# A change to a kernel

A Trainium2 kernel in raw Bass. Each change is traced through the code before it is run; then its result is given, and at the end why.

## The inputs

From the reference program:

~~~python
kernel_name = 'mk_sandwich_d1_jaxref_r8_d6efd1'
_drawn_inputs = setup_inputs
def setup_inputs(seed: int=0):
    np.random.seed(seed)
    _w = jnp.asarray
    def _L0_attn_setup():
        import jax, jax.numpy as jnp
        import numpy as np
        K_FACTOR = 0.5
        key = jax.random.key(seed)
        k1, k2, k3, k4 = jax.random.split(key, 4)
        B, S, H, I = (1, 256, 512, 1376)
        x = jax.random.normal(k1, (B, S, H), dtype=jnp.float32)
        w_gate = jax.random.normal(k2, (I, H), dtype=jnp.float32) * 0.02
        w_up = jax.random.normal(k3, (I, H), dtype=jnp.float32) * 0.02
        w_down = jax.random.normal(k4, (H, I), dtype=jnp.float32) * 0.02
        return {'x': x, 'w_gate': w_gate, 'w_up': w_up, 'w_down': w_down}
    _L0_attn_in = _L0_attn_setup()
    def _L0_ffn_setup():
        import jax, jax.numpy as jnp
        import numpy as np
        D = 512
        F = 1376
        B, S = (4, 256)
        key = jax.random.key(seed)
        k_x, k_g, k_u, k_d = jax.random.split(key, 4)
        scale = 0.02
        return {'x': jax.random.normal(k_x, (B, S, D), dtype=jnp.float32), 'W_gate': jax.random.normal(k_g, (F, D), dtype=jnp.float32) * scale, 'W_up': jax.random.normal(k_u, (F, D), dtype=jnp.float32) * scale, 'W_down': jax.random.normal(k_d, (D, F), dtype=jnp.float32) * scale}
    _L0_ffn_in = _L0_ffn_setup()
    _d = {'L0_attn_x': _L0_attn_in['x'], 'L0_attn_w_gate': _L0_attn_in['w_gate'], 'L0_attn_w_up': _L0_attn_in['w_up'], 'L0_attn_w_down': _L0_attn_in['w_down'], 'L0_ffn_W_gate': _L0_ffn_in['W_gate'], 'L0_ffn_W_up': _L0_ffn_in['W_up'], 'L0_ffn_W_down': _L0_ffn_in['W_down']}
    _x0 = _d['L0_attn_x']
    _d['L0_attn_x'] = jax.random.normal(jax.random.fold_in(jax.random.key(seed), 1), (4, 512, 512), dtype=_x0.dtype)
    del _x0
    return _d
def setup_inputs(seed=0):
    import zlib
    import numpy as np
    out = dict(_drawn_inputs(seed))
    spreads = {}
    factors = {}
    for name, (base, spread) in spreads.items():
        noise = np.random.default_rng([zlib.crc32(name.encode()), seed]).standard_normal(out[name].shape)
        drawn = base * np.exp(spread * noise) if base else spread * noise
        out[name] = jnp.asarray(drawn.astype(out[name].dtype))
    for name, factor in factors.items():
        out[name] = (out[name] * factor).astype(out[name].dtype)
    return out
~~~

## The kernel

This version passes the check below.

~~~python
import numpy as np
import concourse.bass as bass
from concourse import mybir
from contextlib import ExitStack
F32 = mybir.dt.float32
F32R = mybir.dt.float32r
BF16 = mybir.dt.bfloat16
I32 = mybir.dt.int32
ALU = mybir.AluOpType
ACT = mybir.ActivationFunctionType
AX = mybir.AxisListType
P = 128
class Tile:
    def __init__(self, i, m, c):
        self.i, self.m, self.c = i, m, c
    def __add__(self, n):
        return Tile(self.i, self.m + n.m, self.c + n.c) if isinstance(n, Tile) else Tile(self.i, self.m, self.c + n)
    def __sub__(self, n):
        return Tile(self.i, self.m, self.c - n)
    def __mul__(self, n):
        return Tile(self.i, self.m * n, self.c * n)
    __radd__, __rmul__ = __add__, __mul__
def at(n):
    return n.i * n.m + n.c if isinstance(n, Tile) else n
def sandwich(nc, x, w_gate, w_up, w_down, W_gate, W_up, W_down, out):
    B, S, H = x.shape
    I = w_gate.shape[0]
    TOK = B * S
    TILES = TOK // P
    KC = H // P
    JC = -(-I // P)
    LASTJ = I - (JC - 1) * P
    IP = JC * P
    CW = [460, 460, 456]
    CO = [0, 460, 920]
    TG = [(0, 4), (4, 4), (8, 3)]
    assert sum(CW) == I and H == 512 and TOK % (2 * P) == 0 and I == 1376
    EPS = 1e-5
    K = I // 2
    WINDOW = 8
    AIM = K + (WINDOW - 1) / 2
    GUESS, DENSITY = 0.79, 0.63
    GAIN = [1.0, 1.0, 0.7, 0.5, 0.7]
    STEPS = len(GAIN)
    xf = x.rearrange("b s h -> (b s) h")
    of = out.rearrange("b s h -> (b s) h")
    x1 = nc.dram_tensor("x1_scratch", (TOK, H), F32, kind="Internal").ap()
    weights = [(w_gate, w_up, w_down), (W_gate, W_up, W_down)]
    ctx = ExitStack()
    with ctx:
        def sb(name, shape, dt=F32):
            return ctx.enter_context(nc.sbuf_tensor(name, shape, dt))
        def sem(name):
            return ctx.enter_context(nc.semaphore(name))
        gu_hi = [sb(n, [P, KC, I], F32R) for n in ("gate_hi", "up_hi")]
        gu_lo = [sb(n, [P, KC, I], F32R) for n in ("gate_lo", "up_lo")]
        down_hi = sb("down_hi", [P, JC, H], F32R)
        down_lo = sb("down_lo", [P, JC, H], F32R)
        NSTAGE = 7
        stage = sb("stage", [P, NSTAGE, H])
        ident = sb("ident", [P, P])
        xin = sb("xin", [P, 2, H])
        xres = sb("xres", [P, 2, H])
        xT_hi = [sb(f"xT_hi{i}", [P, KC, P], F32R) for i in range(2)]
        xT_lo = [sb(f"xT_lo{i}", [P, KC, P], F32R) for i in range(2)]
        absv = sb("absv", [P, 2, I])
        prod = sb("prod", [P, 2, IP])
        below = sb("below", [P, I])
        junk = sb("junk", [P, I], BF16)
        hT_hi = sb("hT_hi", [P, JC, P], F32R)
        hT_lo = sb("hT_lo", [P, JC, P], F32R)
        xstat = sb("xstat", [P, 6])
        xmv = sb("xmv", [P, 2])
        xrstd = sb("xrstd", [P, 2])
        ystat = sb("ystat", [P, 6])
        ymv = sb("ymv", [P, 2])
        yrstd = sb("yrstd", [P, 2])
        ybias = sb("ybias", [P, 1])
        half = sb("half", [P, 1])
        asum = sb("asum", [P, 2])
        gains = sb("gains", [P, STEPS])
        unit = sb("unit", [P, STEPS])
        thr = sb("thr", [P, 2])
        sgn = sb("sgn", [P, 2])
        err = sb("err", [P, 1])
        ymean = sb("ymean", [P, 1])
        move = sb("move", [P, 1])
        delta = sb("delta", [P, 1])
        rank = sb("rank", [P, 1])
        tied = sb("tied", [P, 1])
        top = sb("top", [P, 8])
        iota = sb("iota", [P, 2, 8])
        pick = sb("pick", [P, 2, 8])
        kth = sb("kth", [P, 1])
        nxt = sb("nxt", [P, 1])
        flag = sb("flag", [P, 32])
        flagT = sb("flagT", [P, 32])
        flagq = sb("flagq", [P, 4])
        anyflag = sb("anyflag", [P, 1], I32)
        ebit = sb("ebit", [P, 1])
        ecnt = sb("ecnt", [P, 1])
        eadd = sb("eadd", [P, 1], I32)
        ecand = sb("ecand", [P, 1], I32)
        eth = sb("eth", [P, 1], I32)
        gu_ps = [ctx.enter_context(nc.psum_tensor(f"gu_ps{i}", [P, 512], F32)) for i in range(4)]
        tr_ps = [ctx.enter_context(nc.psum_tensor(f"tr_ps{i}", [P, 4, P], F32)) for i in range(3)]
        y_ps = ctx.enter_context(nc.psum_tensor("y_ps", [P, H], F32))
        stage_in = [sem(f"stage_in{i}") for i in range(NSTAGE)]
        w_tr, whi_done, wlo_done = sem("w_tr"), sem("whi_done"), sem("wlo_done")
        x_in = [sem(f"x_in{i}") for i in range(2)]
        xres_in = [sem(f"xres_in{i}") for i in range(2)]
        stored = [sem(f"stored{i}") for i in range(2)]
        consts = sem("consts")
        g_done, u_done, x_tr, h_tr, y_done = map(sem, ("g_done", "u_done", "x_tr", "h_tr", "y_done"))
        silu_done, xhi_done, hhi_done, ynorm_done, counted = map(
            sem, ("silu_done", "xhi_done", "hhi_done", "ynorm_done", "counted"))
        a_done, p_done, xn_done, xlo_done, hlo_done, res_done = map(
            sem, ("a_done", "p_done", "xn_done", "xlo_done", "hlo_done", "res_done"))
        xst, xag, yst, yag = map(sem, ("xst", "xag", "yst", "yag"))
        below_done, top_done, rank_done, pick_done, flag_done, flagT_done, any_done, h_done = map(
            sem, ("below_done", "top_done", "rank_done", "pick_done", "flag_done", "flagT_done",
                  "any_done", "h_done"))
        xr_done, yr_done, thr_done, pool_step = map(sem, ("xr_done", "yr_done", "thr_done", "pool_step"))
        exact = sem("exact")
        passed = sem("passed")
        block = ctx.enter_context(nc.Block())
        T2 = 2 * TILES
        PREP = {
            "pe": {0: {"G0": (11, 14), "G1": (14, 17), "G2": (17, 20), "X": (20, 22), "U1": (22, 25),
                       "U2": (25, 28), "N": (28, 31), "end": (31, 33)},
                   15: {"D1": (33, 36), "D2": (36, 39), "end": (39, 44)},
                   16: {"G0": (44, 47), "G1": (47, 50), "G2": (50, 53), "X": (53, 55)},
                   17: {"G1": (55, 58), "G2": (58, 61), "U0": (61, 64), "U1": (64, 66)}},
            "act": {0: {"G0": (11, 14), "G1": (14, 17), "G2": (17, 20), "X": (20, 22), "C0": (22, 24),
                        "C1": (24, 26), "C2": (26, 28), "C3": (28, 30), "C4": (30, 32), "C5": (32, 33)},
                    15: {"C3": (33, 35), "C4": (35, 37), "C5": (37, 39), "end": (39, 44)},
                    16: {"G0": (44, 47), "G1": (47, 50), "G2": (50, 53), "X": (53, 55)},
                    17: {"G1": (55, 58), "G2": (58, 61), "H": (61, 66)}},
            "dve": {0: {"X": (11, 14), "A": (14, 22), "U1": (22, 24), "U2": (24, 26), "end": (26, 33)},
                    15: {"end": (33, 44)},
                    16: {"X": (44, 47), "A": (47, 55)},
                    17: {"X": (55, 58), "A": (58, 61), "U0": (61, 64), "U1": (64, 66)}},
        }
        def prepare(engine, chunk, j, place):
            if isinstance(j, int):
                for w in range(*PREP[engine].get(j, {}).get(place, (0, 0))):
                    chunk(w)
        def pipeline(eng, step):
            for b in range(2):
                j0 = b * TILES
                step(j0, 0, b, prev=b - 1 if b else None, next_=b)
                step(j0 + 1, 1, b, prev=b, next_=b)
                step(j0 + 2, 0, b, prev=b, next_=b)
                with eng.Fori(0, (TILES - 4) // 2) as i:
                    j = Tile(i, 2, j0 + 3)
                    step(j, 1, b, prev=b, next_=b)
                    step(j + 1, 0, b, prev=b, next_=b)
                step(j0 + TILES - 1, 1, b, prev=b, next_=b + 1 if b == 0 else None)
            step(T2, 0, None, prev=1, next_=None)
        def weight_chunk(w):
            b, n = divmod(w, 3 * JC)
            m, c = divmod(n, JC)
            return b, m, c, P if c < JC - 1 else LASTJ
        @block.sync
        def _(sp):
            def rows(t, j, b):
                return t[bass.ds(at((j - b * TILES) * P), P), :]
            def load_x(j, par, b):
                if not isinstance(j, int) or j >= 2:
                    sp.wait_ge(x_tr, at(j - 1))
                if b == 1:
                    sp.wait_ge(stored[par], at((j - TILES - par) * 8 + 16))
                sp.dma_start(xin[:, par, :], rows(xf if b == 0 else x1, j, b)).then_inc(x_in[par], 16)
            def load_w(w):
                b, m, c, size = weight_chunk(w)
                slot = w % NSTAGE
                if w >= NSTAGE:
                    sp.wait_ge(w_tr, w - NSTAGE + 1)
                if m < 2:
                    src, dst = weights[b][m][c * P:c * P + size, :], stage[0:size, slot, :]
                else:
                    src = weights[b][2][:, c * P:c * P + size].rearrange("(r p) q -> p r q", p=P)
                    dst = stage[:, slot, :].rearrange("p (r q) -> p r q", q=P)[:, :, 0:size]
                sp.dma_start(dst, src).then_inc(stage_in[slot], 16)
            def store(j, par, b):
                sp.wait_ge(res_done, at(j + 1))
                sp.dma_start(rows(x1 if b == 0 else of, j, b), xres[:, par, :]).then_inc(stored[par], 16)
            def load_res(j, par, b):
                if not isinstance(j, int) or j >= 2:
                    sp.wait_ge(stored[par], at((j - par) * 8))
                sp.dma_start(xres[:, par, :], rows(xf if b == 0 else x1, j, b)).then_inc(xres_in[par], 16)
            def step(j, par, b, prev, next_, ahead=True):
                if next_ is not None and ahead:
                    load_x(j + 1, 1 - par, next_)
                if not isinstance(j, int):
                    store(j - 2, par, b)
                elif j >= 2:
                    store(j - 2, par, (j - 2) // TILES)
                if prev is not None:
                    load_res(j - 1, 1 - par, prev)
            load_x(0, 0, 0)
            load_x(1, 1, 0)
            for w in range(3 * JC):
                load_w(w)
            step(1, 1, 0, 0, 0)
            step(2, 0, 0, 0, 0)
            with sp.Fori(0, (TILES - 4) // 2) as i:
                j = Tile(i, 2, 3)
                step(j, 1, 0, 0, 0)
                step(j + 1, 0, 0, 0, 0)
            load_x(TILES, 0, 1)
            load_x(TILES + 1, 1, 1)
            step(TILES - 1, 1, 0, 0, 1, ahead=False)
            for w in range(3 * JC, 5 * JC):
                load_w(w)
            step(TILES, 0, 1, 0, 1, ahead=False)
            load_x(TILES + 2, 0, 1)
            for w in range(5 * JC, 6 * JC):
                load_w(w)
            step(TILES + 1, 1, 1, 1, 1, ahead=False)
            step(TILES + 2, 0, 1, 1, 1)
            with sp.Fori(0, (TILES - 4) // 2) as i:
                j = Tile(i, 2, TILES + 3)
                step(j, 1, 1, 1, 1)
                step(j + 1, 0, 1, 1, 1)
            step(T2 - 1, 1, 1, 1, None)
            step(T2, 0, 1, 1, None)
            store(T2 - 1, 1, 1)
            for i in range(2):
                sp.wait_ge(stored[i], 16 * TILES)
        @block.tensor
        def _(pe):
            sent = {"x": 0, "h": 0, "w": 0}
            def transpose_weights(w):
                b, m, c, size = weight_chunk(w)
                slot = w % NSTAGE
                pe.wait_ge(stage_in[slot], 16 * (w // NSTAGE + 1))
                if w >= 3:
                    pe.wait_ge(wlo_done, w - 2)
                pe.wait_ge(xlo_done, sent["x"])
                if sent["h"]:
                    pe.wait_ge(hlo_done, 3 * sent["h"])
                for r in range(KC):
                    if m < 2:
                        last = nc.tensor.transpose(tr_ps[w % 3][:, r, 0:size],
                                                   stage[0:size, slot, r * P:(r + 1) * P],
                                                   ident[0:size, 0:size])
                    else:
                        last = nc.tensor.transpose(tr_ps[w % 3][0:size, r, :],
                                                   stage[:, slot, r * P:r * P + size], ident[:, :])
                last.then_inc(w_tr, 1)
                sent["w"] = w + 1
            def matrix_ready(count):
                pe.wait_ge(wlo_done, count * JC)
            def transpose_x(j, par, wait_h):
                pe.wait_ge(xn_done, at(j + 1))
                if isinstance(j, int) and sent["w"]:
                    pe.wait_ge(wlo_done, sent["w"])
                if wait_h is not None:
                    pe.wait_ge(hlo_done, at(wait_h))
                for c in range(KC):
                    last = nc.tensor.transpose(tr_ps[0][:, c, :], xin[:, par, c * P:(c + 1) * P], ident[:, :])
                last.then_inc(x_tr, 1)
                if isinstance(j, int):
                    sent["x"] = j + 1
            def product(j, par, m, n):
                q = (3 * m + n) + 2 * par
                bank = gu_ps[q % 4]
                first = isinstance(j, int) and j == 0
                if (m, n) == (0, 0) and not first:
                    pe.wait_ge(silu_done, at(3 * j))
                elif m == 0 and not first:
                    pe.wait_ge(p_done, at(3 * j - 3 + n))
                elif (m, n) == (1, 0) and not first:
                    pe.wait_ge(p_done, at(3 * j))
                elif m == 1 and n > 0:
                    pe.wait_ge(silu_done, at(3 * j + n))
                cols = slice(CO[n], CO[n] + CW[n])
                for c in range(KC):
                    for i, (xt, w) in enumerate(((xT_hi, gu_lo), (xT_lo, gu_hi), (xT_hi, gu_hi))):
                        last = nc.tensor.matmul(bank[:, 0:CW[n]], xt[par][:, c, :], w[m][:, c, cols],
                                                start=(c == 0 and i == 0), stop=(c == KC - 1 and i == 2))
                last.then_inc((g_done, u_done)[m], 1)
            def transpose_h(j, par, blk):
                if isinstance(j, int):
                    pe.wait_ge(wlo_done, sent["w"])
                if blk == 0:
                    pe.wait_ge(h_done, at(j + 1))
                else:
                    pe.wait_ge(p_done, at(3 * j + 3))
                for g, (c0, cn) in enumerate(TG):
                    for c in range(cn):
                        last = nc.tensor.transpose(tr_ps[g][:, c, :],
                                                   prod[:, par, (c0 + c) * P:(c0 + c + 1) * P], ident[:, :])
                    last.then_inc(h_tr, 1)
                if isinstance(j, int):
                    sent["h"] = j + 1
            def down(j):
                if not isinstance(j, int) or j >= 1:
                    pe.wait_ge(res_done, at(j))
                if isinstance(j, int) and j % TILES == 0:
                    matrix_ready(3 * (j // TILES + 1))
                for g, (c0, cn) in enumerate(TG):
                    prepare("pe", transpose_weights, j + 1, f"D{g}")
                    pe.wait_ge(hlo_done, at(3 * j + g + 1))
                    for c in range(c0, c0 + cn):
                        k = P if c < JC - 1 else LASTJ
                        for i, (h, w) in enumerate(((hT_hi, down_lo), (hT_lo, down_hi), (hT_hi, down_hi))):
                            last = nc.tensor.matmul(y_ps[:, :], h[0:k, c, :], w[0:k, c, :],
                                                    start=(c == 0 and i == 0),
                                                    stop=(c == JC - 1 and i == 2))
                last.then_inc(y_done, 1)
            def step(j, par, b, prev, next_):
                static = isinstance(j, int)
                def weights_at(place):
                    prepare("pe", transpose_weights, j, place)
                if b is not None:
                    if static and j % TILES == 0:
                        matrix_ready(3 * b + 1)
                        pe.wait_ge(xlo_done, at(j + 1))
                        weights_at("G0")
                        product(j, par, 0, 0)
                    for n in (1, 2):
                        weights_at(f"G{n}")
                        product(j, par, 0, n)
                    weights_at("X")
                    if next_ is not None:
                        transpose_x(j + 1, 1 - par, None if static and j < 2 else 3 * (j - 1))
                    if static and j % TILES == 0:
                        matrix_ready(3 * b + 2)
                    for n in range(3):
                        weights_at(f"U{n}")
                        product(j, par, 1, n)
                if prev is not None:
                    if next_ is not None:
                        pe.wait_ge(xlo_done, at(j + 2))
                    if not static or j >= 2:
                        pe.wait_ge(hlo_done, at(3 * (j - 1)))
                    transpose_h(j - 1, 1 - par, prev)
                weights_at("N")
                if next_ is not None and next_ == b:
                    pe.wait_ge(xlo_done, at(j + 2))
                    product(j + 1, 1 - par, 0, 0)
                if prev is not None:
                    down(j - 1)
                weights_at("end")
            pe.wait_ge(consts, CONSTS)
            transpose_x(0, 0, None)
            for w in range(JC):
                transpose_weights(w)
            pipeline(pe, step)
        @block.scalar
        def _(act):
            def split_weights_hi(w):
                b, m, c, size = weight_chunk(w)
                if b == 1 and c == 0:
                    act.wait_ge((g_done, u_done, y_done)[m], TILES * (3 if m < 2 else 1))
                act.wait_ge(w_tr, w + 1)
                if m < 2:
                    src, dst = tr_ps[w % 3][:, :, 0:size], gu_hi[m][:, :, c * P:c * P + size]
                else:
                    src = tr_ps[w % 3][0:size, :, :].rearrange("q r p -> q (r p)")
                    dst = down_hi[0:size, c, :]
                nc.scalar.activation(dst, src, ACT.Copy).then_inc(whi_done, 1)
            def count(j, par, n):
                act.wait_ge(thr_done, at(STEPS * j + j + n + 1))
                nc.scalar.activation(junk[:, :], absv[:, par, :], ACT.Sign, bias=thr[:, par:par + 1],
                                     scale=-1.0, accum_out=sgn[:, par:par + 1]).then_inc(counted, 1)
            def silu(j, par, n):
                act.wait_ge(g_done, at(3 * j + n + 1))
                if n == 0 and (not isinstance(j, int) or j >= 2):
                    act.wait_ge(h_tr, at(3 * (j - 1)))
                q = n + 2 * par
                nc.scalar.activation(prod[:, par, CO[n]:CO[n] + CW[n]], gu_ps[q % 4][:, 0:CW[n]],
                                     ACT.Silu).then_inc(silu_done, 1)
            def split_x_hi(j, par):
                act.wait_ge(x_tr, at(j + 1))
                if not isinstance(j, int) or j >= 2:
                    act.wait_ge(u_done, at(3 * (j - 1)))
                nc.scalar.activation(xT_hi[par][:, :, :], tr_ps[0][:, :, :], ACT.Copy).then_inc(xhi_done, 1)
            def split_h_hi(j):
                for g, (c0, cn) in enumerate(TG):
                    act.wait_ge(h_tr, at(3 * j + g + 1))
                    if g == 0 and (not isinstance(j, int) or j >= 1):
                        act.wait_ge(y_done, at(j))
                    nc.scalar.activation(hT_hi[:, c0:c0 + cn, :], tr_ps[g][:, 0:cn, :],
                                         ACT.Copy).then_inc(hhi_done, 1)
            def normalise_y(j):
                act.wait_ge(yr_done, at(j + 1))
                nc.scalar.activation(y_ps[:, :], y_ps[:, :], ACT.Identity, bias=ybias[:, 0:1],
                                     scale=yrstd[:, 0:1]).then_inc(ynorm_done, 1)
            def step(j, par, b, prev, next_):
                static = isinstance(j, int)
                def weights_at(place):
                    prepare("act", split_weights_hi, j, place)
                if b is not None:
                    if static and j % TILES == 0:
                        weights_at("G0")
                        silu(j, par, 0)
                    for n in (1, 2):
                        weights_at(f"G{n}")
                        silu(j, par, n)
                weights_at("X")
                if next_ is not None:
                    split_x_hi(j + 1, 1 - par)
                if not static or j >= 2:
                    normalise_y(j - 2)
                if b == 0:
                    for n in range(3):
                        weights_at(f"C{n}")
                        count(j, par, n)
                weights_at("H")
                if prev is not None:
                    split_h_hi(j - 1)
                if next_ is not None and next_ == b:
                    silu(j + 1, 1 - par, 0)
                if b == 0:
                    for n in range(3, STEPS + 1):
                        weights_at(f"C{n}")
                        count(j, par, n)
                weights_at("end")
            split_x_hi(0, 0)
            for w in range(JC):
                split_weights_hi(w)
            pipeline(act, step)
            normalise_y(T2 - 1)
        @block.vector
        def _(dve):
            for n in range(8):
                nc.vector.memset(iota[:, 0, n:n + 1], float(n))
                nc.vector.memset(iota[:, 1, n:n + 1], float(n + 1) if n < 7 else -1e6)
            for n, g in enumerate(GAIN):
                nc.vector.memset(gains[:, n:n + 1], g)
            nc.vector.memset(flag[:, :], 0.0)
            nc.vector.memset(prod[:, :, I:IP], 0.0)
            nc.vector.memset(half[:, :], -0.5).then_inc(consts, 1)
            dve.wait_ge(consts, CONSTS)
            def split_weights_lo(w):
                b, m, c, size = weight_chunk(w)
                dve.wait_ge(whi_done, w + 1)
                if m < 2:
                    src, cols = tr_ps[w % 3][:, :, 0:size], slice(c * P, c * P + size)
                    hi, lo = gu_hi[m][:, :, cols], gu_lo[m][:, :, cols]
                else:
                    src = tr_ps[w % 3][0:size, :, :].rearrange("q r p -> q (r p)")
                    hi, lo = down_hi[0:size, c, :], down_lo[0:size, c, :]
                nc.vector.tensor_tensor(lo, src, hi.bitcast(F32), ALU.subtract).then_inc(wlo_done, 1)
            def x_stats(j, par):
                dve.wait_ge(x_in[par], at((j - par) * 8 + 16))
                if not isinstance(j, int) or j >= 1:
                    dve.wait_ge(xn_done, at(j))
                nc.vector.bn_stats(xstat[:, :], xin[:, par, :]).then_inc(xst, 1)
                dve.wait_ge(xst, at(j + 1))
                dve.sem_inc(passed)
                nc.vector.bn_aggr(xmv[:, :], xstat[:, :]).then_inc(xag, 1)
            def x_normalise(j, par):
                dve.wait_ge(xr_done, at(j + 1))
                nc.vector.tensor_scalar(xin[:, par, :], xin[:, par, :], xmv[:, 0:1], xrstd[:, 1:2],
                                        ALU.subtract, ALU.mult).then_inc(xn_done, 1)
            def split_x_lo(j, par):
                dve.wait_ge(xhi_done, at(j + 1))
                nc.vector.tensor_tensor(xT_lo[par][:, :, :], tr_ps[0][:, :, :],
                                        xT_hi[par][:, :, :].bitcast(F32), ALU.subtract).then_inc(xlo_done, 1)
            def split_h_lo(j):
                for g, (c0, cn) in enumerate(TG):
                    dve.wait_ge(hhi_done, at(3 * j + g + 1))
                    nc.vector.tensor_tensor(hT_lo[:, c0:c0 + cn, :], tr_ps[g][:, 0:cn, :],
                                            hT_hi[:, c0:c0 + cn, :].bitcast(F32),
                                            ALU.subtract).then_inc(hlo_done, 1)
            def y_stats(j):
                dve.wait_ge(y_done, at(j + 1))
                nc.vector.bn_stats(ystat[:, :], y_ps[:, :]).then_inc(yst, 1)
                dve.wait_ge(yst, at(j + 1))
                dve.sem_inc(passed)
                nc.vector.bn_aggr(ymv[:, :], ystat[:, :]).then_inc(yag, 1)
            def add_residual(j, par):
                dve.wait_ge(ynorm_done, at(j + 1))
                dve.wait_ge(xres_in[par], at((j - par) * 8 + 16))
                nc.vector.tensor_tensor(xres[:, par, :], y_ps[:, :], xres[:, par, :],
                                        ALU.add).then_inc(res_done, 1)
            def abs_values(j, par):
                dve.wait_ge(silu_done, at(3 * j + 3))
                nc.vector.scalar_tensor_tensor(absv[:, par, :], prod[:, par, 0:I], -1.0, prod[:, par, 0:I],
                                               ALU.mult, ALU.max,
                                               accum_out=asum[:, par:par + 1]).then_inc(a_done, 1)
            def times_up(j, par, n, b):
                dve.wait_ge(u_done, at(3 * j + n + 1))
                dve.wait_ge(silu_done, at(3 * j + n + 1))
                if n == 0 and b == 0:
                    dve.wait_ge(a_done, at(j + 1))
                q = (3 + n) + 2 * par
                nc.vector.tensor_tensor(prod[:, par, CO[n]:CO[n] + CW[n]], gu_ps[q % 4][:, 0:CW[n]],
                                        prod[:, par, CO[n]:CO[n] + CW[n]], ALU.mult).then_inc(p_done, 1)
            def exact_path(par):
                done = [0]
                def then(ins):
                    done[0] += 1
                    ins.then_inc(exact, 1)
                    dve.wait_ge(exact, done[0])
                nc.vector.memset(eth[:, :], 0)
                then(nc.vector.memset(ebit[:, :], float(1 << 30)))
                with dve.Fori(0, 31):
                    dve.sem_clear(exact)
                    done[0] = 0
                    then(nc.vector.tensor_scalar(eadd[:, :], ebit[:, :], 1.0, None, ALU.mult))
                    then(nc.vector.tensor_tensor(ecand[:, :], eth[:, :], eadd[:, :], ALU.bitwise_or))
                    then(nc.vector.tensor_scalar(below[:, :], absv[:, par, :], ecand[:, :].bitcast(F32), None,
                                                 ALU.is_ge, ALU.add, accum_out=ecnt[:, :]))
                    then(nc.vector.tensor_scalar(eadd[:, :], ecnt[:, :], float(I - K) + 0.5, ebit[:, :],
                                                 ALU.is_gt, ALU.mult))
                    then(nc.vector.tensor_tensor(eth[:, :], eth[:, :], eadd[:, :], ALU.bitwise_or))
                    then(nc.vector.tensor_scalar(ebit[:, :], ebit[:, :], 0.5, None, ALU.mult))
                dve.sem_clear(exact)
                done[0] = 0
                eT = eth[:, :].bitcast(F32)
                then(nc.vector.tensor_scalar(below[:, :], absv[:, par, :], eT, None, ALU.is_lt, ALU.add,
                                             accum_out=ecnt[:, :]))
                then(nc.vector.tensor_scalar(ecnt[:, :], ecnt[:, :], -1.0, float(K), ALU.mult, ALU.add))
                then(nc.vector.tensor_scalar(below[:, :], absv[:, par, :], eT, None, ALU.is_equal))
                then(nc.vector.tensor_tensor_scan(below[:, :], below[:, :], below[:, :], 0.0, ALU.add, ALU.max))
                then(nc.vector.tensor_scalar(below[:, :], below[:, :], ecnt[:, :], None, ALU.is_gt))
                then(nc.vector.scalar_tensor_tensor(below[:, :], absv[:, par, :], eT, below[:, :],
                                                    ALU.is_equal, ALU.mult))
                then(nc.vector.scalar_tensor_tensor(absv[:, par, :], absv[:, par, :], eT, below[:, :],
                                                    ALU.is_gt, ALU.add))
                then(nc.vector.memset(kth[:, :], 0.5))
                dve.sem_clear(exact)
            def find_below(j, par):
                dve.wait_ge(thr_done, at(STEPS * j + j + STEPS + 1))
                nc.vector.scalar_tensor_tensor(below[:, :], absv[:, par, :], thr[:, par:par + 1],
                                               absv[:, par, :], ALU.is_le, ALU.mult).then_inc(below_done, 1)
            def find_top(j):
                dve.wait_ge(below_done, at(j + 1))
                dve.sem_inc(passed)
                nc.vector.max(top[:, :], below[:, :]).then_inc(top_done, 1)
            def find_flag(j, par):
                dve.wait_ge(counted, at(STEPS * j + j + STEPS + 1))
                nc.vector.tensor_scalar(rank[:, :], sgn[:, par:par + 1], 0.5, I / 2 - K, ALU.mult,
                                        ALU.add).then_inc(rank_done, 1)
                dve.wait_ge(rank_done, at(j + 1))
                dve.wait_ge(top_done, at(j + 1))
                nc.vector.scalar_tensor_tensor(pick[:, 0, :], iota[:, 0, :], rank[:, 0:1], top[:, :],
                                               ALU.is_equal, ALU.mult, accum_out=kth[:, :]).then_inc(pick_done, 1)
                nc.vector.scalar_tensor_tensor(pick[:, 1, :], iota[:, 1, :], rank[:, 0:1], top[:, :],
                                               ALU.is_equal, ALU.mult, accum_out=nxt[:, :]).then_inc(pick_done, 1)
                dve.wait_ge(pick_done, at(2 * j + 2))
                nc.vector.tensor_tensor(tied[:, :], kth[:, :], nxt[:, :], ALU.is_equal).then_inc(flag_done, 1)
                dve.wait_ge(flag_done, at(2 * j + 1))
                nc.vector.scalar_tensor_tensor(flag[:, 0:1], top[:, 0:1], thr[:, par:par + 1], tied[:, :],
                                               ALU.is_equal, ALU.max).then_inc(flag_done, 1)
                dve.wait_ge(flag_done, at(2 * j + 2))
                nc.vector.transpose(flagT[:, :], flag[:, :]).then_inc(flagT_done, 1)
                dve.wait_ge(flagT_done, at(j + 1))
                for q in range(4):
                    last = nc.vector.tensor_reduce(flagq[0:1, q:q + 1], flagT[32 * q:32 * q + 1, :], axis=AX.X,
                                                   op=ALU.max)
                last.then_inc(any_done, 1)
                dve.wait_ge(any_done, at(2 * j + 1))
                nc.vector.tensor_reduce(anyflag[0:1, :], flagq[0:1, :], axis=AX.X, op=ALU.max).then_inc(any_done, 1)
            def select(j, par):
                dve.wait_ge(any_done, at(2 * j + 2))
                dve.sem_inc(passed)
                flagged = dve.value_load(anyflag[0:1, 0:1], min_val=0, max_val=1)
                with dve.If(flagged > 0):
                    exact_path(par)
                nc.vector.scalar_tensor_tensor(prod[:, par, 0:I], absv[:, par, :], kth[:, 0:1],
                                               prod[:, par, 0:I], ALU.is_gt, ALU.mult).then_inc(h_done, 1)
            def step(j, par, b, prev, next_):
                static = isinstance(j, int)
                def weights_at(place):
                    prepare("dve", split_weights_lo, j, place)
                if next_ is not None:
                    x_stats(j + 1, 1 - par)
                weights_at("X")
                if prev == 0:
                    find_below(j - 1, 1 - par)
                if next_ is not None:
                    x_normalise(j + 1, 1 - par)
                if prev == 0:
                    find_top(j - 1)
                if not static or j >= 2:
                    y_stats(j - 2)
                weights_at("A")
                if b == 0:
                    abs_values(j, par)
                if next_ is not None:
                    split_x_lo(j + 1, 1 - par)
                if prev == 0:
                    find_flag(j - 1, 1 - par)
                    select(j - 1, 1 - par)
                if not static or j >= 2:
                    add_residual(j - 2, par)
                for n in range(3):
                    weights_at(f"U{n}")
                    if b is not None:
                        times_up(j, par, n, b)
                if prev is not None:
                    split_h_lo(j - 1)
                weights_at("end")
            x_stats(0, 0)
            x_normalise(0, 0)
            split_x_lo(0, 0)
            for w in range(JC):
                split_weights_lo(w)
            pipeline(dve, step)
            y_stats(T2 - 1)
            add_residual(T2 - 1, 1)
        @block.gpsimd
        def _(pool):
            ident_z = nc.gpsimd.memset(ident[:, :], 0.0)
            ident_z.then_inc(pool_step, 1)
            pool.wait_ge(pool_step, 1)
            nc.gpsimd.affine_select(out=ident[:, :], in_=ident[:, :], compare_op=ALU.not_equal, fill=1.0,
                                    base=0, pattern=[[-1, P]], channel_multiplier=1).then_inc(consts, 1)
            pool.wait_ge(consts, 2)
            def rstd(mv, r, k):
                nc.gpsimd.tensor_scalar(r[:, 0:1], mv[:, 1:2], EPS, None, ALU.add).then_inc(pool_step, 1)
                pool.wait_ge(pool_step, at(k + 1))
                return nc.gpsimd.tensor_tensor(r[:, 1:2], r[:, 0:1], half[:, :], ALU.pow)
            def x_rstd(j, k):
                pool.wait_ge(xag, at(j + 1))
                pool.sem_inc(passed)
                rstd(xmv, xrstd, k).then_inc(xr_done, 1)
            def y_rstd(j, k):
                pool.wait_ge(yag, at(j + 1))
                if not isinstance(j, int) or j >= 1:
                    pool.wait_ge(ynorm_done, at(j))
                pool.sem_inc(passed)
                rstd(ymv, yrstd, k).then_inc(pool_step, 1)
                pool.wait_ge(pool_step, at(k + 2))
                pool.sem_inc(passed)
                nc.gpsimd.tensor_scalar(ymean[:, :], ymv[:, 0:1], -1.0, None, ALU.mult).then_inc(pool_step, 1)
                pool.wait_ge(pool_step, at(k + 3))
                nc.gpsimd.tensor_tensor(ybias[:, :], ymean[:, :], yrstd[:, 1:2], ALU.mult).then_inc(pool_step, 1)
                pool.wait_ge(pool_step, at(k + 4))
                pool.sem_inc(passed)
                nc.gpsimd.tensor_copy(yrstd[:, 0:1], yrstd[:, 1:2]).then_inc(yr_done, 1)
            def first_guess(j, par):
                pool.wait_ge(a_done, at(j + 1))
                pool.sem_inc(passed)
                nc.gpsimd.tensor_scalar(unit[:, :], gains[:, :], asum[:, par:par + 1],
                                        1.0 / (2 * I * I * DENSITY), ALU.mult, ALU.mult)
                nc.gpsimd.tensor_scalar(thr[:, par:par + 1], asum[:, par:par + 1], GUESS / I, None,
                                        ALU.mult).then_inc(thr_done, 1)
            def newton(j, par, n, k):
                pool.wait_ge(counted, at(STEPS * j + j + n + 1))
                pool.wait_ge(thr_done, at(STEPS * j + j + n + 1))
                pool.sem_inc(passed)
                nc.gpsimd.tensor_scalar(err[:, :], sgn[:, par:par + 1], -1.0, float(2 * AIM - I),
                                        ALU.mult, ALU.add).then_inc(pool_step, 1)
                pool.wait_ge(pool_step, at(k + 1))
                pool.sem_inc(passed)
                nc.gpsimd.tensor_scalar(move[:, :], err[:, :], err[:, :], float((WINDOW - 1) ** 2) + 0.5,
                                        ALU.mult, ALU.is_gt).then_inc(pool_step, 1)
                pool.wait_ge(pool_step, at(k + 2))
                nc.gpsimd.tensor_tensor(delta[:, :], err[:, :], move[:, :], ALU.mult).then_inc(pool_step, 1)
                pool.wait_ge(pool_step, at(k + 3))
                pool.sem_inc(passed)
                nc.gpsimd.tensor_scalar(thr[:, par:par + 1], delta[:, :], unit[:, n:n + 1],
                                        thr[:, par:par + 1], ALU.mult, ALU.add).then_inc(thr_done, 1)
            XK, YK, NK = 1, 4, 3
            def step(j, par, b, prev, next_):
                static = isinstance(j, int)
                k = (1 + XK * (min(j + 1, T2) if static else j + 1) + YK * (max(j - 2, 0) if static else j - 2)
                     + NK * STEPS * (j if b == 0 else TILES))
                if next_ is not None:
                    x_rstd(j + 1, k)
                    k = k + XK
                if not static or j >= 2:
                    y_rstd(j - 2, k)
                    k = k + YK
                if b == 0:
                    first_guess(j, par)
                    for n in range(STEPS):
                        newton(j, par, n, k)
                        k = k + NK
            x_rstd(0, 1)
            pipeline(pool, step)
            y_rstd(T2 - 1, 1 + XK * T2 + YK * (T2 - 1) + NK * STEPS * TILES)
CONSTS = 2
_INS = ["L0_attn_x", "L0_attn_w_gate", "L0_attn_w_up", "L0_attn_w_down",
        "L0_ffn_W_gate", "L0_ffn_W_up", "L0_ffn_W_down"]
def kernel(**inputs):
    import concourse.bacc as _bacc
    from concourse.bass_utils import run_bass_kernel_spmd as _run
    nc = _bacc.Bacc("TRN2", target_bir_lowering=False, num_devices=1)
    arrays, args = {}, []
    for name in _INS:
        a = np.ascontiguousarray(inputs[name])
        arrays[f"in_{name}"] = a
        args.append(nc.dram_tensor(f"in_{name}", a.shape, mybir.dt.from_np(a.dtype), kind="ExternalInput").ap())
    shape = inputs["L0_attn_x"].shape
    args.append(nc.dram_tensor("out_0", shape, F32, kind="ExternalOutput").ap())
    sandwich(nc, *args)
    r = _run(nc, [arrays], core_ids=[0])
    return r.results[0]["out_0"]
~~~

## The check

Each version is built for the chip and then run in the instruction-level simulator with its race detector on. The run must end, and the outputs must be finite and agree with the reference within bounds. A version can fail by a data race, a semaphore race, a deadlock, NaN or inf, wrong values, a read of memory that it has not written, or a refusal by the build. The simulator fills memory that was never written with NaN and refuses most reads of bytes that still belong to an earlier tile. The race detector takes semaphore waits and drains, with what follows from them, as order. Queue order serves between TensorE's matmuls and transposes, except in the row-tile case below; on another engine it does not order a compute instruction's write after an earlier compute instruction's read, whatever the distance. It also counts as data races, when nothing orders them, two engines on one PSUM bank and 32-partition quadrant, reads included; two matmuls from different row tiles of one tiling mode into one bank and quadrant; and two Pool instructions in which different Q7 cores both read or both write the same 16 partitions, the cores being counted from each operand's start partition. A wait on an engine's compute instruction covers its earlier compute instructions. Most reads of SBUF or PSUM bytes last written under another tensor's name are refused, padding included.

## Change 1, to the kernel above

~~~diff
--- before.py
+++ after.py
@@ -105,6 +105,8 @@
         gu_ps = [ctx.enter_context(nc.psum_tensor(f"gu_ps{i}", [P, 512], F32)) for i in range(4)]
         tr_ps = [ctx.enter_context(nc.psum_tensor(f"tr_ps{i}", [P, 4, P], F32)) for i in range(3)]
         y_ps = ctx.enter_context(nc.psum_tensor("y_ps", [P, H], F32))
+        def y_bank(j):
+            return gu_ps[0] if isinstance(j, int) and j == 2 * TILES - 1 else y_ps
         stage_in = [sem(f"stage_in{i}") for i in range(NSTAGE)]
         w_tr, whi_done, wlo_done = sem("w_tr"), sem("whi_done"), sem("wlo_done")
         x_in = [sem(f"x_in{i}") for i in range(2)]
@@ -259,7 +261,7 @@
                 if wait_h is not None:
                     pe.wait_ge(hlo_done, at(wait_h))
                 for c in range(KC):
-                    last = nc.tensor.transpose(tr_ps[0][:, c, :], xin[:, par, c * P:(c + 1) * P], ident[:, :])
+                    last = nc.tensor.transpose(tr_ps[2][:, c, :], xin[:, par, c * P:(c + 1) * P], ident[:, :])
                 last.then_inc(x_tr, 1)
                 if isinstance(j, int):
                     sent["x"] = j + 1
@@ -281,7 +283,7 @@
                         last = nc.tensor.matmul(bank[:, 0:CW[n]], xt[par][:, c, :], w[m][:, c, cols],
                                                 start=(c == 0 and i == 0), stop=(c == KC - 1 and i == 2))
                 last.then_inc((g_done, u_done)[m], 1)
-            def transpose_h(j, par, blk):
+            def transpose_h(j, par, blk, x_next):
                 if isinstance(j, int):
                     pe.wait_ge(wlo_done, sent["w"])
                 if blk == 0:
@@ -289,6 +291,8 @@
                 else:
                     pe.wait_ge(p_done, at(3 * j + 3))
                 for g, (c0, cn) in enumerate(TG):
+                    if g == 2 and x_next:
+                        pe.wait_ge(xlo_done, at(j + 3))
                     for c in range(cn):
                         last = nc.tensor.transpose(tr_ps[g][:, c, :],
                                                    prod[:, par, (c0 + c) * P:(c0 + c + 1) * P], ident[:, :])
@@ -296,7 +300,9 @@
                 if isinstance(j, int):
                     sent["h"] = j + 1
             def down(j):
-                if not isinstance(j, int) or j >= 1:
+                if isinstance(j, int) and j == T2 - 1:
+                    pe.wait_ge(silu_done, 3 * T2)
+                elif not isinstance(j, int) or j >= 1:
                     pe.wait_ge(res_done, at(j))
                 if isinstance(j, int) and j % TILES == 0:
                     matrix_ready(3 * (j // TILES + 1))
@@ -306,7 +312,7 @@
                     for c in range(c0, c0 + cn):
                         k = P if c < JC - 1 else LASTJ
                         for i, (h, w) in enumerate(((hT_hi, down_lo), (hT_lo, down_hi), (hT_hi, down_hi))):
-                            last = nc.tensor.matmul(y_ps[:, :], h[0:k, c, :], w[0:k, c, :],
+                            last = nc.tensor.matmul(y_bank(j)[:, :], h[0:k, c, :], w[0:k, c, :],
                                                     start=(c == 0 and i == 0),
                                                     stop=(c == JC - 1 and i == 2))
                 last.then_inc(y_done, 1)
@@ -332,11 +338,9 @@
                         weights_at(f"U{n}")
                         product(j, par, 1, n)
                 if prev is not None:
-                    if next_ is not None:
-                        pe.wait_ge(xlo_done, at(j + 2))
                     if not static or j >= 2:
                         pe.wait_ge(hlo_done, at(3 * (j - 1)))
-                    transpose_h(j - 1, 1 - par, prev)
+                    transpose_h(j - 1, 1 - par, prev, next_ is not None)
                 weights_at("N")
                 if next_ is not None and next_ == b:
                     pe.wait_ge(xlo_done, at(j + 2))
@@ -377,7 +381,7 @@
                 act.wait_ge(x_tr, at(j + 1))
                 if not isinstance(j, int) or j >= 2:
                     act.wait_ge(u_done, at(3 * (j - 1)))
-                nc.scalar.activation(xT_hi[par][:, :, :], tr_ps[0][:, :, :], ACT.Copy).then_inc(xhi_done, 1)
+                nc.scalar.activation(xT_hi[par][:, :, :], tr_ps[2][:, :, :], ACT.Copy).then_inc(xhi_done, 1)
             def split_h_hi(j):
                 for g, (c0, cn) in enumerate(TG):
                     act.wait_ge(h_tr, at(3 * j + g + 1))
@@ -387,7 +391,7 @@
                                          ACT.Copy).then_inc(hhi_done, 1)
             def normalise_y(j):
                 act.wait_ge(yr_done, at(j + 1))
-                nc.scalar.activation(y_ps[:, :], y_ps[:, :], ACT.Identity, bias=ybias[:, 0:1],
+                nc.scalar.activation(y_bank(j)[:, :], y_bank(j)[:, :], ACT.Identity, bias=ybias[:, 0:1],
                                      scale=yrstd[:, 0:1]).then_inc(ynorm_done, 1)
             def step(j, par, b, prev, next_):
                 static = isinstance(j, int)
@@ -403,19 +407,21 @@
                 weights_at("X")
                 if next_ is not None:
                     split_x_hi(j + 1, 1 - par)
-                if not static or j >= 2:
+                if not (static and j == T2) and (not static or j >= 2):
                     normalise_y(j - 2)
                 if b == 0:
-                    for n in range(3):
+                    for n in range(2):
                         weights_at(f"C{n}")
                         count(j, par, n)
                 weights_at("H")
                 if prev is not None:
                     split_h_hi(j - 1)
+                if static and j == T2:
+                    normalise_y(j - 2)
                 if next_ is not None and next_ == b:
                     silu(j + 1, 1 - par, 0)
                 if b == 0:
-                    for n in range(3, STEPS + 1):
+                    for n in range(2, STEPS + 1):
                         weights_at(f"C{n}")
                         count(j, par, n)
                 weights_at("end")
@@ -459,7 +465,7 @@
                                         ALU.subtract, ALU.mult).then_inc(xn_done, 1)
             def split_x_lo(j, par):
                 dve.wait_ge(xhi_done, at(j + 1))
-                nc.vector.tensor_tensor(xT_lo[par][:, :, :], tr_ps[0][:, :, :],
+                nc.vector.tensor_tensor(xT_lo[par][:, :, :], tr_ps[2][:, :, :],
                                         xT_hi[par][:, :, :].bitcast(F32), ALU.subtract).then_inc(xlo_done, 1)
             def split_h_lo(j):
                 for g, (c0, cn) in enumerate(TG):
@@ -469,14 +475,14 @@
                                             ALU.subtract).then_inc(hlo_done, 1)
             def y_stats(j):
                 dve.wait_ge(y_done, at(j + 1))
-                nc.vector.bn_stats(ystat[:, :], y_ps[:, :]).then_inc(yst, 1)
+                nc.vector.bn_stats(ystat[:, :], y_bank(j)[:, :]).then_inc(yst, 1)
                 dve.wait_ge(yst, at(j + 1))
                 dve.sem_inc(passed)
                 nc.vector.bn_aggr(ymv[:, :], ystat[:, :]).then_inc(yag, 1)
             def add_residual(j, par):
                 dve.wait_ge(ynorm_done, at(j + 1))
                 dve.wait_ge(xres_in[par], at((j - par) * 8 + 16))
-                nc.vector.tensor_tensor(xres[:, par, :], y_ps[:, :], xres[:, par, :],
+                nc.vector.tensor_tensor(xres[:, par, :], y_bank(j)[:, :], xres[:, par, :],
                                         ALU.add).then_inc(res_done, 1)
             def abs_values(j, par):
                 dve.wait_ge(silu_done, at(3 * j + 3))
@@ -583,18 +589,20 @@
                 weights_at("A")
                 if b == 0:
                     abs_values(j, par)
-                if next_ is not None:
-                    split_x_lo(j + 1, 1 - par)
                 if prev == 0:
                     find_flag(j - 1, 1 - par)
                     select(j - 1, 1 - par)
+                if next_ is not None:
+                    split_x_lo(j + 1, 1 - par)
+                if static and j == T2:
+                    split_h_lo(j - 1)
                 if not static or j >= 2:
                     add_residual(j - 2, par)
                 for n in range(3):
                     weights_at(f"U{n}")
                     if b is not None:
                         times_up(j, par, n, b)
-                if prev is not None:
+                if prev is not None and not (static and j == T2):
                     split_h_lo(j - 1)
                 weights_at("end")
             x_stats(0, 0)
~~~

### Trace

1. The hunks in order.
- `y_bank(j)` returns `gu_ps[0]` for static j = 2·TILES−1, and `y_ps` otherwise.
- `transpose_x` writes `tr_ps[2]` instead of `tr_ps[0]`.
- `transpose_h` gains `x_next`. Before group 2 it waits `xlo_done` at j+3.
- `down` at T2−1 waits `silu_done` 3·T2 instead of `res_done`, and writes `y_bank(j)`.
- The PE `step` loses its `xlo_done` j+2 wait ahead of `transpose_h`.
- `split_x_hi` reads `tr_ps[2]`, and `normalise_y` uses `y_bank`.
- The ACT `step` moves `normalise_y(T2-2)` after `split_h_hi`. It also moves place "C2" and count 2 from before "H", `split_h_hi` and `silu(j+1,…,0)` to after them.
- `split_x_lo` reads `tr_ps[2]`; `y_stats` and `add_residual` use `y_bank`.
- The DVE `step` puts `split_x_lo` after `find_flag`/`select`. At j = T2 it puts `split_h_lo` ahead of `add_residual`.
- `PREP` does not appear in the diff.

2. Sizes: x is (4, 512, 512), so TOK = 2048, TILES = 16 and T2 = 32. I = 1376 gives JC = 11 and LASTJ = 96. PSUM holds 4 + 3 + 1 = 8 one-bank tensors; no bank is added.

3. Last output in `gu_ps[0]`: does any product still own the bank? Tile 31 has par 1, so q = 3m+n+2. The gate uses banks 2, 3, 0 and up uses 1, 2, 3. Bank 0 is last written by G2 and last read by `silu(31,1,2)`, the 96th increment of `silu_done`. `pe.wait_ge(silu_done, 3 * T2)` waits for 96. Earlier readers of that bank are covered by the waits of the products that reused it. The first matmul has `start` set; the output is 512 fp32 columns, exactly one bank. `y_stats(31)`, `normalise_y(31)` and `add_residual(31)` all receive the static 31. This closes.

4. The j = 32 tail: do the reorders block each other? ACT runs `split_h_hi(31)`, which needs `h_tr` 94..96 and `y_done` 31. `transpose_h(31)` needs `p_done` 96, from DVE step 31, and `hlo_done` 93. DVE step 32 does `y_stats(30)`, then `split_h_lo(31)`, then `add_residual(30)`. The last needs `ynorm_done` 31, which ACT gives after its h copies. `y_rstd(31)` waits `ynorm_done` 31 before overwriting `yrstd`. No cycle here.

5. `tr_ps[2]` shared by x and h in steady state, say j = 5. `transpose_x(6)` waits `hlo_done` 12, so all of h(3) has been read. `transpose_h(4)` groups 0 and 1 use `tr_ps[0]` and `tr_ps[1]`, whose last h readers are covered by `hlo_done` 12. Group 2 waits `xlo_done` 4+3 = 7, which is `split_x_lo(6)`, and that follows `xhi_done` 7. Both readers of the bank are done. At j = 31, `next_` is None and no x transpose was made, so skipping the wait is right.

6. DVE steady order: `select(j-1)` now precedes `split_x_lo(j+1)`. `find_flag(j-1)` needs all six counts of tile j−1, which ACT issues at the end of step j−1, before anything of step j. PE can start `transpose_h` groups 0 and 1 after `h_done`, and stops at group 2 until `split_x_lo` runs. That split needs only `split_x_hi(j+1)`, which ACT runs before `split_h_hi(j-1)`. No cycle arises there.

7. Weight preparation with the new bank. The opening `transpose_x(0)` uses `tr_ps[2]`; `transpose_weights(0)` waits `xlo_done` 1, so w = 2 cannot overwrite x. In step 0, `transpose_x(1)` waits `wlo_done` 22 after weights 20 and 21. Later weight transposes wait `xlo_done` 2. This closes.

8. Does moving "C2" agree with the unchanged `PREP`? ACT step 0 is now: "G0" to "X" (weights 11..21), `split_x_hi(1)`, "C0" (22, 23), count 0, "C1" (24, 25), count 1, then `silu(1,1,0)`, and only then "C2" (26, 27). Here `prev` is None, so there is no h work. After "C1", `whi_done` reaches 26 (weights 0..25).

9. PE in step 0: "U1" transposes 22..24 and "U2" transposes 25..27, around `product(0,0,1,1)` and `product(0,0,1,2)`. Under `if w >= 3: pe.wait_ge(wlo_done, w - 2)`, w = 27 needs `wlo_done` 25, which is attainable. Then `weights_at("N")` covers 28, 29, 30. They need `wlo_done` 26, 27 and 28. Only after them does PE reach `product(j + 1, 1 - par, 0, 0)`.

10. DVE raises `wlo_done` for weight 26 in "end" (26, 33), after `dve.wait_ge(whi_done, w + 1)`, i.e. 27. ACT raises `whi_done` to 27 only in "C2". So w = 28 passes at `wlo_done` 26, and w = 29 waits for 27.

11. What must ACT pass before "C2"? `silu(1,1,0)` executes `act.wait_ge(g_done, at(3 * j + n + 1))` = 4. Tile 0's three gate products give `g_done` 3. The fourth increment belongs to `product(1,1,0,0)`, queued on PE behind `transpose_weights(29)`. No other instruction increments `g_done`.

12. The cycle is ACT `silu(1)` → PE `product(1,0,0)` → PE weight 29 → DVE split of 26 → ACT split of 26 → behind `silu(1)`. Could another path free it? `whi_done` is raised only in `split_weights_hi` and `wlo_done` only in `split_weights_lo`. Each engine takes its own waits in program order, so nothing breaks the ring. Before the change "C2" stood ahead of the silu, giving `wlo_done` 28, exactly what w = 30 asks for.

13. Could a race surface earlier? Up to this point PE, ACT, DVE and Pool have not passed step 0, and step 7 orders its uses of `tr_ps[2]`. The new operands keep shape and memory, and the tail of step 3 is never reached.

14. Ranking: the ring in step 0 is met on every schedule, because it rests on semaphore values 27 and 4 rather than on timing. No other fault was found. The forecast is a deadlock during the first step, with weights 26 and 27 never split.

Verdict before the run: it deadlocks (chance of passing: 3 in 100).

### Result

The version deadlocked.

~~~text
DeadlockException: Deadlock detected!
simulate(): machine quiescent with 24 timeline(s) still parked — deadlock:
  core 0 I-119: parked on SemWait { wait: SyncWait { sync_type: semaphore, id: 132, ant_name: Some("res_done"), wait_mode: sem_ge_imm, wait_value: Some(1), wait_reg: None }, receive_overhead_ns: 0 }
  core 0 I-2643: parked on SemWait { wait: SyncWait { sync_type: semaphore, id: 117, ant_name: Some("g_done"), wait_mode: sem_ge_imm, wait_value: Some(4), wait_reg: None }, receive_overhead_ns: 8 }
  core 0 I-3221: parked on SemWait { wait: SyncWait { sync_type: semaphore, id: 108, ant_name: Some("whi_done"), wait_mode: sem_ge_imm, wait_value: Some(27), wait_reg: None }, receive_overhead_ns: 7 }
[cut]
~~~

## Trying a fix

Steps 11 and 12 found it: `g_done` 4 is ACT's `silu(1,1,0)`, `whi_done` 27 DVE's split of weight 26; `res_done` 1 is sync's `store(0)`, behind them. PE's entry is cut. Weights 26 and 27 must precede that silu; place "H" does, and leaves count 2 moved.

~~~diff
--- before.py
+++ after.py
@@ -135,5 +135,5 @@
                    17: {"G1": (55, 58), "G2": (58, 61), "U0": (61, 64), "U1": (64, 66)}},
             "act": {0: {"G0": (11, 14), "G1": (14, 17), "G2": (17, 20), "X": (20, 22), "C0": (22, 24),
-                        "C1": (24, 26), "C2": (26, 28), "C3": (28, 30), "C4": (30, 32), "C5": (32, 33)},
+                        "C1": (24, 26), "H": (26, 28), "C3": (28, 30), "C4": (30, 32), "C5": (32, 33)},
                     15: {"C3": (33, 35), "C4": (35, 37), "C5": (37, 39), "end": (39, 44)},
                     16: {"G0": (44, 47), "G1": (47, 50), "G2": (50, 53), "X": (53, 55)},
~~~

ACT now raises `whi_done` to 28 before `silu(1,1,0)`, DVE reaches `wlo_done` 28, and PE passes weight 30 to the awaited product. Weights 28 to 32 still follow in order. Tiles 15 to 17 keep their tables, and their waits close when recounted. The risk is a fault in the shared `tr_ps[2]` or in the tail through `gu_ps[0]`, neither reached before; the recount of both finds none. Chance of passing: 91 in 100.

The patched version passed the check.

The run confirms that the patch cures the ring with count 2 still moved; the patched version was not run on a chip. It adds no wait and gives up no part of the change: ACT's two splits from "C2" now sit in "H", after count 1 and ahead of the silu. The forecast's "neither reached before" is false for `tr_ps[2]`: x tiles 0 and 1 had used it; its sharing with h was unreached.

## Why change 1 failed

The rule comes from the code's semaphore waits: a split that PE needs before it can post `g_done` must stand ahead of ACT's wait for that count. Before the change "C2" preceded the silu, so `wlo_done` could reach 28, enough for w = 30. A chip would hang too (not run): the waits form the cycle, and the Trainium skill's page "Debugging Trainium Hangs" names an unsatisfiable set of waits as a cause.

The trace in hindsight. The forecast was right. Steps 8 to 12 decided it: they set the moved "C2" against the unchanged `PREP` and derived the two counts that the message prints. Step 6 is loose, since ACT issues only counts 2 to 5 at the end of a step, while counts 0 and 1 come earlier, ahead of place "H". The patched version keeps the shared `tr_ps[2]`, the last output in `gu_ps[0]` and the reordered tail at T2, so the doubts closed in steps 3 to 7 are settled for this check. Step 14 named no second fault, and the run showed none.

To carry over. When a placed slot is moved across a wait in one engine's stream, recount the work that a static table assigns to that slot: compare the largest value the other engine needs before it can post that wait with what is issued ahead of the wait.
